# # Reordered start-up of the attention pipeline in the raw Bass pre-LN block kernel, with the first steps unrolled on PE, ScalarE, VectorE and GpSimd

A Trainium2 kernel in raw Bass, reviewed for correctness before it was run.

## The reference

~~~python
import numpy as np
import jax
import jax.numpy as jnp
def _softmax(x, axis=-1):
    return jax.nn.softmax(x, axis=axis)
def _gelu(x):
    return jax.nn.gelu(x, approximate=True)
def _silu(x):
    return jax.nn.silu(x)
def _sigmoid(x):
    return jax.nn.sigmoid(x)
def _layernorm(x, axis=-1, eps=1e-05):
    m = jnp.mean(x, axis=axis, keepdims=True)
    v = jnp.var(x, axis=axis, keepdims=True)
    return (x - m) / jnp.sqrt(v + eps)
def _scatter_add(tgt, idx, src, axis=0):
    return tgt.at[idx].add(src)
def _segment_sum(src, seg, n):
    return jax.ops.segment_sum(src, seg, n)
kernel_name = 'mk_seq_preln_d1_jaxref_r8_e4fd31'
def setup_inputs(seed: int=0):
    np.random.seed(seed)
    _w = jnp.asarray
    def _L0_attn_setup():
        import jax, jax.numpy as jnp
        import numpy as np
        HIDDEN = 256
        NUM_HEADS = 16
        HEAD_DIM = 128
        WINDOW = 128
        ROPE_THETA = 10000.0
        B, L = (1, 512)
        def _apply_rotary(x, cos, sin):
            d2 = x.shape[-1] // 2
            x1, x2 = (x[..., :d2], x[..., d2:])
            return jnp.concatenate([x1 * cos - x2 * sin, x2 * cos + x1 * sin], axis=-1)
        key = jax.random.key(seed)
        k0, k1, k2, k3, k4 = jax.random.split(key, 5)
        s = 1.0 / np.sqrt(HIDDEN)
        return {'hidden_states': jax.random.normal(k0, (B, L, HIDDEN), dtype=jnp.float32), 'wq': jax.random.normal(k1, (HIDDEN, NUM_HEADS * HEAD_DIM), dtype=jnp.float32) * s, 'wk': jax.random.normal(k2, (HIDDEN, NUM_HEADS * HEAD_DIM), dtype=jnp.float32) * s, 'wv': jax.random.normal(k3, (HIDDEN, NUM_HEADS * HEAD_DIM), dtype=jnp.float32) * s, 'wo': jax.random.normal(k4, (NUM_HEADS * HEAD_DIM, HIDDEN), dtype=jnp.float32) * s}
    _L0_attn_in = _L0_attn_setup()
    def _L0_ffn_setup():
        import jax, jax.numpy as jnp
        import numpy as np
        EPS = 1e-08
        def _bit_quant(w):
            scale = jnp.maximum(jnp.mean(jnp.abs(w)), EPS)
            w_ternary = jnp.clip(jnp.round(w / scale), -1.0, 1.0)
            return w + jax.lax.stop_gradient(w_ternary - w)
        key = jax.random.key(seed)
        k = jax.random.split(key, 5)
        emb, dff = (256, 1024)
        B, S = (4, 256)
        x = jax.random.normal(k[0], (B, S, emb), dtype=jnp.float32)
        w1 = jax.random.normal(k[1], (dff, emb), dtype=jnp.float32) * 0.02
        b1 = jax.random.normal(k[2], (dff,), dtype=jnp.float32) * 0.02
        w2 = jax.random.normal(k[3], (emb, dff), dtype=jnp.float32) * 0.02
        b2 = jax.random.normal(k[4], (emb,), dtype=jnp.float32) * 0.02
        return {'x': x, 'w1': w1, 'b1': b1, 'w2': w2, 'b2': b2}
    _L0_ffn_in = _L0_ffn_setup()
    _d = {'L0_attn_hidden_states': _L0_attn_in['hidden_states'], 'L0_attn_wq': _L0_attn_in['wq'], 'L0_attn_wk': _L0_attn_in['wk'], 'L0_attn_wv': _L0_attn_in['wv'], 'L0_attn_wo': _L0_attn_in['wo'], 'L0_ffn_w1': _L0_ffn_in['w1'], 'L0_ffn_b1': _L0_ffn_in['b1'], 'L0_ffn_w2': _L0_ffn_in['w2'], 'L0_ffn_b2': _L0_ffn_in['b2']}
    _x0 = _d['L0_attn_hidden_states']
    _d['L0_attn_hidden_states'] = jax.random.normal(jax.random.fold_in(jax.random.key(seed), 1), (1, 1024, 256), dtype=_x0.dtype)
    del _x0
    return _d
def reference(L0_attn_hidden_states, L0_attn_wq, L0_attn_wk, L0_attn_wv, L0_attn_wo, L0_ffn_w1, L0_ffn_b1, L0_ffn_w2, L0_ffn_b2):
    def _L0_attn_ref(hidden_states, wq, wk, wv, wo):
        import jax, jax.numpy as jnp
        import numpy as np
        HIDDEN = 256
        NUM_HEADS = 16
        HEAD_DIM = 128
        WINDOW = 128
        ROPE_THETA = 10000.0
        B, L = (1, 512)
        def _apply_rotary(x, cos, sin):
            d2 = x.shape[-1] // 2
            x1, x2 = (x[..., :d2], x[..., d2:])
            return jnp.concatenate([x1 * cos - x2 * sin, x2 * cos + x1 * sin], axis=-1)
        Bsz, Ln, _ = hidden_states.shape
        dtype = hidden_states.dtype
        scale = HEAD_DIM ** (-0.5)
        def split_heads(x):
            return x.reshape(Bsz, Ln, NUM_HEADS, HEAD_DIM).transpose(0, 2, 1, 3)
        q = split_heads(hidden_states @ wq)
        k = split_heads(hidden_states @ wk)
        v = split_heads(hidden_states @ wv)
        inv_freq = 1.0 / ROPE_THETA ** (jnp.arange(0, HEAD_DIM, 2, dtype=jnp.float32) / HEAD_DIM)
        pos = jnp.arange(Ln, dtype=jnp.float32)
        freqs = pos[:, None] * inv_freq[None, :]
        cos = jnp.cos(freqs).astype(dtype)
        sin = jnp.sin(freqs).astype(dtype)
        q = _apply_rotary(q, cos, sin)
        k = _apply_rotary(k, cos, sin)
        q_pos = jnp.arange(Ln)[:, None]
        k_pos = jnp.arange(Ln)[None, :]
        valid = (k_pos > q_pos - WINDOW) & (k_pos <= q_pos)
        neg = jnp.finfo(dtype).min
        attn = jnp.einsum('bhqd,bhkd->bhqk', q, k) * scale
        attn = jnp.where(valid, attn, neg)
        attn = jax.nn.softmax(attn, axis=-1)
        out = jnp.einsum('bhqk,bhkd->bhqd', attn, v)
        out = out.transpose(0, 2, 1, 3).reshape(Bsz, Ln, NUM_HEADS * HEAD_DIM)
        return out @ wo
    def _L0_ffn_ref(x, w1, b1, w2, b2):
        import jax, jax.numpy as jnp
        import numpy as np
        EPS = 1e-08
        def _bit_quant(w):
            scale = jnp.maximum(jnp.mean(jnp.abs(w)), EPS)
            w_ternary = jnp.clip(jnp.round(w / scale), -1.0, 1.0)
            return w + jax.lax.stop_gradient(w_ternary - w)
        w1q = _bit_quant(w1)
        w2q = _bit_quant(w2)
        h = jnp.einsum('bsd,fd->bsf', x, w1q) + b1
        h = jax.nn.gelu(h, approximate=False)
        return jnp.einsum('bsf,df->bsd', h, w2q) + b2
    x = L0_attn_hidden_states
    x = x + _L0_attn_ref(_layernorm(x, axis=-1), L0_attn_wq, L0_attn_wk, L0_attn_wv, L0_attn_wo)
    x = x + _L0_ffn_ref(_layernorm(x, axis=-1), L0_ffn_w1, L0_ffn_b1, L0_ffn_w2, L0_ffn_b2)
    return x
_drawn_inputs = setup_inputs
def setup_inputs(seed=0):
    import zlib
    import numpy as np
    out = dict(_drawn_inputs(seed))
    spreads = {}
    factors = {'L0_ffn_b1': 42.62, 'L0_ffn_b2': 64.0}
    for name, (base, spread) in spreads.items():
        noise = np.random.default_rng([zlib.crc32(name.encode()), seed]).standard_normal(out[name].shape)
        drawn = base * np.exp(spread * noise) if base else spread * noise
        out[name] = jnp.asarray(drawn.astype(out[name].dtype))
    for name, factor in factors.items():
        out[name] = (out[name] * factor).astype(out[name].dtype)
    return out
~~~

## The kernel before

This version passed the check below.

Parts that the change does not touch are left out, as marked.

~~~python
from contextlib import ExitStack
import concourse.bass as bass
from concourse import mybir
P = 128
ALU = mybir.AluOpType
ACT = mybir.ActivationFunctionType
AX = mybir.AxisListType
F32 = mybir.dt.float32
F32R = mybir.dt.float32r
BIG = 3.4028234663852886e38
def preln_block_kernel(nc, x, wq, wk, wv, wo, w1t, b1, w2t, b2, cos_t, sin_t, in_prev, mask_t, ident, out):
    T, D = x.shape
    HD = P
    HEADS = wq.shape[1] // HD
    PAIRS = HEADS // 2
    NT = T // P
    KD = D // P
    F = w1t.shape[1]
    NF = F // P
    HALF = T // 2
    SCALE = float(HD) ** -0.5
    EPS_LN = 1e-5
    EPS_Q = 1e-8
    NW = D * F
    CHUNKS = 4 * HEADS
    STEPS = 4 * HEADS
    assert T == 1024 and D == 256 and F == 1024
    with ExitStack() as ctx:
        def sb(name, shape, dt=F32):
            return ctx.enter_context(nc.sbuf_tensor(name, shape, dt))
        def bank(name):
            return ctx.enter_context(nc.psum_tensor(name, [P, 512], F32))
        def sem(name):
            return ctx.enter_context(nc.semaphore(name))
# ... lines 35 to 89 left out
        PR = [bank(f"PR{i}") for i in range(2)]
        SC = [bank(f"SC{i}") for i in range(2)]
        PT = bank("PT")
        OT = bank("OT")
        VO = [bank(f"VO{i}") for i in range(2)]
# ... lines 95 to 106 left out
        nothing_set = sem("nothing_set")
        no_prev_set = sem("no_prev_set")
        bn_done = sem("bn_done")
        aggr_done = sem("aggr_done")
# ... lines 111 to 124 left out
        sin_done = sem("sin_done")
        rot_done = sem("rot_done")
        rothi_done = sem("rothi_done")
        rotlo_done = sem("rotlo_done")
        scores_done = sem("scores_done")
        merged = sem("merged")
# ... lines 131 to 157 left out
        LP = STEPS - 8
# ... lines 159 to 163 left out
        def chunk(m):
# ... lines 165 to 167 left out
            return 2 * PAIRS - 2 + s // 2 % 2, 2 * (s // 4) + s % 2
        step_of = {step(n): n for n in range(STEPS)}
        chunk_of = {chunk(m): m for m in range(CHUNKS)}
        def fills(n):
            if n >= LP:
                e = 4 * PAIRS
# ... lines 174 to 182 left out
            return (("o", 4 * p + s - 7),) if p > 0 else ()
        in_banks = [("v", 0), ("v", 1)] + [f for n in range(STEPS) for f in fills(n)]
        in_banks += [("o", 4 * PAIRS - 2), ("o", 4 * PAIRS - 1)]
        o_at = {i: at for at, i in enumerate(i for kind, i in in_banks if kind == "o")}
        def before_in_bank(kind, i):
            at = in_banks.index((kind, i))
            earlier = [f for f in in_banks[:at] if f[1] % 2 == i % 2]
            return earlier[-1] if earlier else None
# ... lines 191 to 194 left out
        MEANS_AT = 20
        BELOW_AT = 25
        PIECES = 8
# ... lines 198 to 206 left out
        def _(sp):
# ... lines 208 to 213 left out
                    sp.dma_start(qk_raw[a][:, w], s[:, :, head * HD:(head + 1) * HD]).then_inc(qk_in[a], 16)
            def load_v(pair):
                s = wv.rearrange("(k p) n -> p k n", p=P)
                sp.dma_start(v_raw[:], s[:, :, pair * 2 * HD:(pair + 1) * 2 * HD]).then_inc(v_in, 16)
            def load_o(pair):
                s = wo[pair * 2 * HD:(pair + 1) * 2 * HD, :].rearrange("(a p) n -> p a n", p=P)
                sp.dma_start(o_raw[:], s).then_inc(o_in, 16)
            def load_table(half, table):
                hs = slice(half * HALF, (half + 1) * HALF)
                if table is cos_sb:
                    sp.dma_start(cos_sb[:, hs], cos_t[:, hs]).then_inc(cos_in[half], 16)
                else:
                    for to, fr in ((0, HD // 2), (HD // 2, 0)):
                        sp.dma_start(sin_sb[to:to + HD // 2, hs], sin_t[fr:fr + HD // 2, hs]).then_inc(sin_in[half], 16)
            def load_w12(i):
                if i < 4:
                    fs = slice(i * F // 4, (i + 1) * F // 4)
                    sp.dma_start(w1_raw[:].rearrange("p (k f) -> p k f", k=KD)[:, :, fs],
                                 w1t.rearrange("(k p) f -> p k f", p=P)[:, :, fs]).then_inc(w12_in, 16)
                else:
                    fs = slice((i - 4) * NF // 4, (i - 3) * NF // 4)
                    sp.dma_start(w2_raw[:].rearrange("p (f n) -> p f n", f=NF)[:, fs],
                                 w2t.rearrange("(f p) n -> p f n", p=P)[:, fs]).then_inc(w12_in, 16)
            def swap(m):
                sp.wait_ge(sin_done, m + 1)
                for to, fr in ((0, HD // 2), (HD // 2, 0)):
                    sp.dma_start(swapped[m % 2][to:to + HD // 2, :],
                                 by_sin[m % 2][fr:fr + HD // 2, :]).then_inc(swap_in[m % 2], 16)
            for i in range(2):
                sp.dma_start(xres[:, 2 * i:2 * i + 2], xv[:, 2 * i:2 * i + 2]).then_inc(x_in[i], 16)
            load_head(0)
            sp.dma_start(ident_sb[:], ident).then_inc(ident_in, 16)
            for i in range(2, 4):
                sp.dma_start(xres[:, 2 * i:2 * i + 2], xv[:, 2 * i:2 * i + 2]).then_inc(x_in[i], 16)
            load_table(0, sin_sb)
            load_v(0)
            load_table(0, cos_sb)
            load_table(1, sin_sb)
            load_head(1)
            load_table(1, cos_sb)
            sp.dma_start(in_prev_sb[:], in_prev).then_inc(mask_in, 16)
            sp.dma_start(mask_sb[:].rearrange("p b q -> p (b q)"), mask_t).then_inc(mask_in, 16)
            swap(0)
            swap(1)
            sp.wait_ge(qklo_done, 1)
            load_head(2)
            swap(2)
            swap(3)
            sp.wait_ge(vlo_done, 1)
            load_v(1)
            sp.wait_ge(qklo_done, 2)
            load_head(3)
            load_o(0)
            for n in range(STEPS - 4):
                p, s = n // 8, n % 8
                swap(n + 4)
                if 1 <= n <= 8:
                    load_w12(n - 1)
                if n == 10:
                    sp.dma_start(b1_sb[:], b1).then_inc(bias_in, 16)
                    sp.dma_start(b2_sb[:], b2.rearrange("(a d) -> a d", a=1).broadcast_to([P, D])).then_inc(bias_in, 16)
                if s == 3 and p < PAIRS - 2:
                    sp.wait_ge(qklo_done, 2 * p + 3)
                    load_head(2 * p + 4)
                if s == 7 and p < PAIRS - 2:
                    sp.wait_ge(qklo_done, 2 * p + 4)
                    load_head(2 * p + 5)
                if s == 5 and p < PAIRS - 2:
                    sp.wait_ge(vlo_done, p + 2)
                    load_v(p + 2)
                if s == 1 and p > 0:
                    sp.wait_ge(olo_done, p)
                    load_o(p)
            pieces = [(0, 2), (2, 4), (4, 6), (6, 7), (7, 8)]
            for t0, t1 in pieces:
                sp.wait_ge(fin_done, t1)
                sp.dma_start(ov[:, t0:t1], final[:, t0:t1]).then_inc(out_done, 16)
            sp.wait_ge(out_done, 16 * len(pieces))
        @block.tensor
        def _(pe):
            mm = nc.tensor.matmul
            def transpose_x(ln, half):
                banks = xt_banks[ln, half]
                if ln == 0 and half == 1:
                    pe.wait_ge(xt_lo_done, 2)
                if ln == 1 and half == 0:
                    pe.wait_ge(cos_done, CHUNKS)
                if ln == 1 and half == 1:
                    pe.wait_ge(pt_masked, STEPS)
                    pe.wait_ge(otlo_done, STEPS)
                for t in range(4):
                    pe.wait_ge(xn_ready, ln * NT + half * 4 + t + 1)
# ... lines 306 to 310 left out
            def keep_warm(bank, products):
                for _ in range(products):
                    mm(bank[:, 0:P], mean_ones[:], mean_ones[:], start=True, stop=True)
            def bank_free(kind, i):
                user = before_in_bank(kind, i)
                if user is not None:
                    pe.wait_ge(*((v_copied, user[1] + 1) if user[0] == "v" else (wo_added, o_at[user[1]] + 1)))
            def project(m, split=None):
                head, c = chunk(m)
                a = head % 2
# ... lines 321 to 349 left out
            def project_out(w):
# ... lines 351 to 364 left out
                last.then_inc(wo_done, 1)
            def scores(n):
                head, j = step(n)
                if j % 2 == 0:
                    pe.wait_ge(rotlo_done, chunk_of[head, j + 1] + 1)
                if n >= 2:
                    pe.wait_ge(exp_done, 2 * n - 2)
# ... lines 372 to 381 left out
            def transpose_probs(n):
# ... lines 383 to 389 left out
                last.then_inc(pt_done, 1)
            def weigh_v(n):
                head, j = step(n)
                a = head % 2
# ... lines 394 to 406 left out
            def means_of_abs():
                pe.wait_ge(abs_done, 8)
                pe.wait_ge(pt_masked, MEANS_AT - 1)
                mm(PT[:, 256:264], mean_ones[:], abs_sum[:].rearrange("p k i -> p (k i)"),
                   start=True, stop=True).then_inc(mean_done, 1)
            def fill(n):
                for kind, i in fills(n):
                    (project_v if kind == "v" else project_out)(i)
            def ffn1(k):
                half, f = k // NF, k % NF
                if k == 0:
                    pe.wait_ge(tern_done, 4)
                if k in (2, 3):
                    pe.wait_ge(exp_done, 2 * STEPS)
                if k >= 4:
                    pe.wait_ge(glo_done, k - 3)
                if k in (10, 11):
                    pe.wait_ge(fin_done, k - 7)
                for kd in range(KD):
                    if f == 0:
                        pe.wait_ge(xt_lo_done, (2 + half) * KD + kd + 1)
                    for p_, xt in enumerate((xT_lo, xT_hi)):
                        last = mm(hb[k % 4][:], w1_sb[:, kd, f * P:(f + 1) * P],
                                  xt[:, kd, half * HALF:(half + 1) * HALF],
                                  start=(kd == 0 and p_ == 0), stop=(kd == KD - 1 and p_ == 1))
                last.then_inc(h_done, 1)
            def ffn2(g):
                tiles = (2 * g, 2 * g + 1)
                if g == 0:
                    pe.wait_ge(tern_done, 8)
                    pe.wait_ge(wo_added, 4 * PAIRS)
                if g == 2:
                    pe.wait_ge(fin_done, 2)
                if g == 3:
                    pe.wait_ge(xt_lo_done, 4 * KD)
                for f in range(NF):
                    if g % 2 == 0 or f == NF - 1:
                        pe.wait_ge(glo_done, (g // 2) * NF + f + 1)
                    for t in tiles:
                        for p_, gt in enumerate((gT_lo, gT_hi)):
                            last = mm(yb[t][:, 0:256], gt[:, f, t * P:(t + 1) * P], w2_sb[:, f],
                                      start=(f == 0 and p_ == 0), stop=(f == NF - 1 and p_ == 1))
                        if f == NF - 1:
                            last.then_inc(y_done, 1)
            pe.wait_ge(consts_set, 1)
            keep_warm(VO[0], 13)
            pe.wait_ge(ident_in, 16)
            transpose_x(0, 0)
            keep_warm(VO[0], 7)
            project(0, 0)
            project(1)
            project_v(0)
            project_v(1)
            transpose_x(0, 1)
            project(2, KD)
            for n in range(STEPS):
                scores(n)
                if n == 0:
                    project(3)
                    fill(0)
                if n == MEANS_AT:
                    means_of_abs()
                if n > 0:
                    transpose_probs(n - 1)
                if n + 4 < CHUNKS:
                    project(n + 4)
                if n == STEPS - 1:
                    transpose_x(1, 0)
                if n > 0:
                    fill(n)
                    weigh_v(n - 1)
            ffn1(0)
            ffn1(1)
            transpose_probs(STEPS - 1)
            ffn1(2)
            weigh_v(STEPS - 1)
            ffn1(3)
            project_out(4 * PAIRS - 2)
            ffn1(4)
            project_out(4 * PAIRS - 1)
            for k in range(5, NF):
                ffn1(k)
            ffn2(0)
            transpose_x(1, 1)
            ffn2(1)
            for k in range(NF, 2 * NF):
                ffn1(k)
            ffn2(2)
            ffn2(3)
        @block.scalar
        def _(act):
            copy = nc.scalar.copy
            def xt_hi(ln, half):
                banks = xt_banks[ln, half]
                for kd in range(KD):
                    act.wait_ge(xt_ready, ln * 4 + half * 2 + kd + 1)
                    copy(xT_hi[:, kd, half * HALF:(half + 1) * HALF], banks[kd][:]).then_inc(xt_hi_done, 1)
            def qkhi(head):
                a = head % 2
                act.wait_ge(qk_in[a], 32 * (head // 2 + 1))
                if head >= 2:
                    act.wait_ge(proj_done, 4 * (head - 1))
                copy(qk_hi[a][:], qk_raw[a][:]).then_inc(qkhi_done, 1)
            def vhi(pair):
                act.wait_ge(v_in, 16 * (pair + 1))
                if pair > 0:
                    act.wait_ge(v_done, 4 * pair)
                copy(v_hi[:], v_raw[:]).then_inc(vhi_done, 1)
            def ohi(pair):
                act.wait_ge(o_in, 16 * (pair + 1))
                if pair > 1:
                    act.wait_ge(wo_done, 4 * (pair - 1))
                copy(o_hi[pair % 2][:], o_raw[:]).then_inc(ohi_done, 1)
            def rothi(m):
                head, c = chunk(m)
                act.wait_ge(rot_done, m + 1)
                copy(rot_hi(head, c % 2)[:, half_of(c)], turn[m % 4][:]).then_inc(rothi_done, 1)
            def exps(n):
                act.wait_ge(negmax_done, n + 1)
                for i in range(2):
                    nc.scalar.activation(probs[n % 2][:, i], SC[n % 2][:, i * 256 + P:(i + 1) * 256], ACT.Exp,
                                         bias=negmax[:, n % 2, i:i + 1],
                                         accum_out=rowsum[:, n % 2, i:i + 1]).then_inc(exp_done, 1)
            def scale_probs(n):
                act.wait_ge(rinv_done, n + 1)
                for i in range(2):
                    last = nc.scalar.activation(probs[n % 2][:, i], probs[n % 2][:, i], ACT.Copy,
                                                scale=rinv[:, n % 2, i:i + 1])
                last.then_inc(scaled, 1)
            def copy_v(v):
                c = v % 4
                act.wait_ge(v_done, v + 1)
                copy(v_sb[:, 2 * c:2 * c + 2], VO[v % 2][:].rearrange("p (t n) -> p t n", t=2)).then_inc(v_copied, 1)
            def ot_hi(n):
                head, j = step(n)
                act.wait_ge(pv_done, n + 1)
                copy(oT_hi(head)[:, 2 * j * P:(2 * j + 2) * P], ot_bank(n)[:, 0:256]).then_inc(othi_done, 1)
            def abs_sums(i):
                act.wait_ge(w12_in, 16 * 8)
                raw, dest = piece(i // 4, i % 4)
                nc.scalar.activation(dest, raw, ACT.Abs,
                                     accum_out=abs_sum[:, i // 4, i % 4:i % 4 + 1]).then_inc(abs_done, 1)
            def gelu(k):
                act.wait_ge(h_done, k + 1)
                nc.scalar.activation(hb[k % 4][:], hb[k % 4][:], ACT.Gelu,
                                     bias=b1_sb[:, k % NF:k % NF + 1]).then_inc(gelu_done, 1)
            def ghi(k):
                hs = slice((k // NF) * HALF, (k // NF + 1) * HALF)
                act.wait_ge(gelu_done, k + 1)
                copy(gT_hi[:, k % NF, hs], hb[k % 4][:]).then_inc(ghi_done[1], 1)
            nc.scalar.preload_act_table(ACT.Exp)
            qkhi(0)
            xt_hi(0, 0)
            vhi(0)
            qkhi(1)
            copy_v(0)
            xt_hi(0, 1)
            rothi(0)
            rothi(1)
            copy_v(1)
            for n in range(STEPS):
                p, s = n // 8, n % 8
                if n >= 2:
                    ot_hi(n - 2)
                if n == STEPS - 1:
                    xt_hi(1, 0)
                exps(n)
                if n == STEPS - 1:
                    ot_hi(n - 1)
                    nc.scalar.preload_act_table(ACT.Gelu)
                if n > 0:
                    for kind, i in fills(n - 1):
                        if kind == "v":
                            copy_v(i)
                scale_probs(n)
                if n == 0:
                    rothi(2)
                if n + 3 < CHUNKS:
                    rothi(n + 3)
                if s == 1 and p < PAIRS - 1:
                    qkhi(2 * p + 2)
                if s == 3 and p < PAIRS - 1:
                    vhi(p + 1)
                if s == (4 if p == PAIRS - 2 else 5) and p < PAIRS - 1:
                    qkhi(2 * p + 3)
                if s == 7 and p < PAIRS - 1:
                    ohi(p)
                if s == 2 and p == PAIRS - 1:
                    ohi(p)
                if 10 <= n < 18:
                    abs_sums(n - 10)
            act.wait_ge(bias_in, 32)
            for k in range(2 * NF):
                gelu(k)
                if k == 1:
                    ot_hi(STEPS - 1)
                if k % 2 == 1:
                    ghi(k)
                if k == NF - 1:
                    xt_hi(1, 1)
        @block.vector
        def _(dve):
            tt = nc.vector.tensor_tensor
            def tile_stats(ln, t):
                if ln == 0:
                    dve.wait_ge(x_in[t // 2], 16)
                else:
                    dve.wait_ge(wo_added, max(o_at[4 * PAIRS - 8 + t // 2], o_at[4 * PAIRS - 4 + t // 2]) + 1)
                nc.vector.bn_stats(stats[:, t], xres[:, t]).then_inc(bn_done, 1)
            def moments(ln, half):
                hs = slice(half * 4, half * 4 + 4)
                for t in range(half * 4, half * 4 + 4):
                    dve.wait_ge(bn_done, ln * NT + t + 1)
                    nc.vector.bn_aggr(mv[:, t], stats[:, t]).then_inc(aggr_done, 1)
                dve.wait_ge(aggr_done, ln * NT + half * 4 + 4)
                nc.vector.tensor_scalar(var_eps[:, hs], mv[:, hs, 1], EPS_LN, None, ALU.add).then_inc(var_ready, 1)
            def normalise(ln, half):
                dve.wait_ge(rstd_ready, 2 * ln + half + 1)
                for t in range(half * 4, half * 4 + 4):
                    nc.vector.tensor_scalar(xnorm[:, t], xres[:, t], mv[:, t, 0:1], rstd[:, t:t + 1],
                                            ALU.subtract, ALU.mult).then_inc(xn_ready, 1)
            def xt_lo(ln, half):
                banks = xt_banks[ln, half]
                hs = slice(half * HALF, (half + 1) * HALF)
# ... lines 631 to 634 left out
            def times_table(dest, m, table):
# ... lines 636 to 639 left out
                return tt(dest[:], PR[m % 2][:], table[:, half_of(c)], ALU.mult)
            def times_sin(m):
                dve.wait_ge(proj_done, m + 1)
                if m >= 2:
                    dve.wait_ge(rot_done, m - 1)
                times_table(by_sin[m % 2], m, sin_sb).then_inc(sin_done, 1)
            def times_cos(m):
                if m >= 4:
                    dve.wait_ge(rotlo_done, m - 3)
                times_table(turn[m % 4], m, cos_sb).then_inc(cos_done, 1)
            def rotate(m):
                dve.wait_ge(swap_in[m % 2], 32 * (m // 2 + 1))
                dve.wait_ge(cos_done, m + 1)
                tt(turn[m % 4][:], turn[m % 4][:], swapped[m % 2][:], ALU.add).then_inc(rot_done, 1)
            def rotlo(m):
                head, c = chunk(m)
                dve.wait_ge(rothi_done, m + 1)
                tt(rot_lo(head, c % 2)[:, half_of(c)], turn[m % 4][:], rot_hi(head, c % 2)[:, half_of(c)].bitcast(F32),
                   ALU.subtract).then_inc(rotlo_done, 1)
            def merge(n):
                j = step(n)[1]
                dve.wait_ge(scores_done, n + 1)
# ... lines 662 to 669 left out
                nc.vector.tensor_reduce(negmax[:, n % 2], sc[:, :, 1], AX.X, ALU.max,
                                        negate=True).then_inc(negmax_done, 1)
            def inverse_sum(n):
                dve.wait_ge(exp_done, 2 * n + 2)
                nc.vector.reciprocal(rinv[:, n % 2], rowsum[:, n % 2]).then_inc(rinv_done, 1)
            def mask_pt(n):
                dve.wait_ge(pt_done, n + 1)
                if n > 0:
                    dve.wait_ge(pv_done, n)
                tt(probsT[:], PT[:, 0:256].rearrange("p (i q) -> p i q", i=2).unsqueeze(2).broadcast_to([P, 2, 2, P]),
                   mask_sb[:].unsqueeze(1).broadcast_to([P, 2, 2, P]), ALU.mult).then_inc(pt_masked, 1)
            def ot_lo(n):
                head, j = step(n)
                dve.wait_ge(othi_done, n + 1)
# ... lines 684 to 693 left out
                    nc.vector.tensor_reduce(mean_abs[:, k:k + 1], PT[:, 256 + 4 * k:260 + 4 * k], AX.X,
                                            ALU.add).then_inc(mean_read, 1)
            def thresholds():
                dve.wait_ge(mean_read, 2)
                nc.vector.tensor_scalar(thr[:, :, 0], mean_abs[:], EPS_Q, 0.5, ALU.max, ALU.mult)
                nc.vector.tensor_scalar(thr[:, :, 1], mean_abs[:], EPS_Q, -0.5, ALU.max, ALU.mult).then_inc(thr_done, 1)
            def ternary(i):
                raw, dest = piece(i // 4, i % 4)
                dve.wait_ge(below_done, i + 1)
                if i == 0:
                    dve.wait_ge(thr_done, 1)
                nc.vector.scalar_tensor_tensor(dest, raw, thr[:, i // 4, 0:1], dest.bitcast(F32), ALU.is_gt,
                                               ALU.subtract).then_inc(tern_done, 1)
            def ghi(k):
                hs = slice((k // NF) * HALF, (k // NF + 1) * HALF)
                dve.wait_ge(gelu_done, k + 1)
                nc.vector.tensor_copy(gT_hi[:, k % NF, hs], hb[k % 4][:]).then_inc(ghi_done[0], 1)
            def glo(k):
                hs = slice((k // NF) * HALF, (k // NF + 1) * HALF)
                dve.wait_ge(ghi_done[k % 2], k // 2 + 1)
                tt(gT_lo[:, k % NF, hs], hb[k % 4][:], gT_hi[:, k % NF, hs].bitcast(F32),
                   ALU.subtract).then_inc(glo_done, 1)
            def finish(t):
                dve.wait_ge(b2_added, t + 1)
                dve.wait_ge(y_done, t + 1)
                tt(final[:, t], yb[t][:, 0:256], xres[:, t], ALU.add).then_inc(fin_done, 1)
            nc.vector.memset(mean_ones[:], 1.0 / NW)
            nc.vector.memset(minus_half[:], -0.5).then_inc(consts_set, 1)
            for t in range(4):
                tile_stats(0, t)
            moments(0, 0)
            normalise(0, 0)
            tile_stats(0, 4)
            tile_stats(0, 5)
            xt_lo(0, 0)
            tile_stats(0, 6)
            tile_stats(0, 7)
            moments(0, 1)
            dve.wait_ge(sin_in[0], 32)
            times_sin(0)
            dve.wait_ge(cos_in[0], 16)
            times_cos(0)
            times_sin(1)
            times_cos(1)
            normalise(0, 1)
            rotate(0)
            rotate(1)
            xt_lo(0, 1)
            rotlo(0)
            rotlo(1)
            dve.wait_ge(nothing_set, 1)
            dve.wait_ge(mask_in, 32)
            nc.vector.copy_predicated(no_prev[:], in_prev_sb[:], nothing[:]).then_inc(no_prev_set, 1)
            dve.wait_ge(sin_in[1], 32)
            times_sin(2)
            dve.wait_ge(cos_in[1], 16)
            times_cos(2)
            dve.wait_ge(no_prev_set, 1)
            for n in range(STEPS):
                if n == STEPS - 2:
                    add_out(4 * PAIRS - 3)
                    tile_stats(1, 2)
                    tile_stats(1, 3)
                    moments(1, 0)
                if n == STEPS - 1:
                    ot_lo(n - 2)
                merge(n)
                if n > 0:
                    mask_pt(n - 1)
                if n == MEANS_AT:
                    mean_sums()
                if 1 < n < STEPS - 1:
                    ot_lo(n - 2)
                if n == 0:
                    times_sin(3)
                    times_cos(3)
                if n == STEPS - 2:
                    normalise(1, 0)
                if n + 4 < CHUNKS:
                    times_sin(n + 4)
                inverse_sum(n)
                if n + 4 < CHUNKS:
                    times_cos(n + 4)
                if n <= LP + 4:
                    for kind, w in fills(n - 1):
                        if kind == "o" and n > 0:
                            add_out(w)
                if n == LP + 4:
                    add_out(4 * PAIRS - 7)
                if n == STEPS - 3:
                    add_out(4 * PAIRS - 4)
                    tile_stats(1, 0)
                    tile_stats(1, 1)
                if n == STEPS - 2:
                    add_out(4 * PAIRS - 6)
                if n == MEANS_AT:
                    thresholds()
                i = (n - BELOW_AT - 1) // 2
                if n > BELOW_AT and (n - BELOW_AT) % 2 == 1 and i < PIECES:
                    ternary(i)
            xt_lo(1, 0)
            add_out(4 * PAIRS - 5)
            ot_lo(STEPS - 2)
            mask_pt(STEPS - 1)
            ghi(0)
            glo(0)
            ot_lo(STEPS - 1)
            glo(1)
            add_out(4 * PAIRS - 2)
            ghi(2)
            glo(2)
            glo(3)
            tile_stats(1, 4)
            tile_stats(1, 5)
            add_out(4 * PAIRS - 1)
            tile_stats(1, 6)
            tile_stats(1, 7)
            moments(1, 1)
            ghi(4)
            glo(4)
            normalise(1, 1)
            glo(5)
            ghi(6)
            glo(6)
            glo(7)
            xt_lo(1, 1)
            for t in range(4):
                finish(t)
            for k in range(NF, 2 * NF, 2):
                ghi(k)
                glo(k)
                glo(k + 1)
            for t in range(4, NT):
                finish(t)
        @block.gpsimd
        def _(pool):
            tt = nc.gpsimd.tensor_tensor
            def rsqrt(ln, half):
                hs = slice(half * 4, half * 4 + 4)
                pool.wait_ge(var_ready, 2 * ln + half + 1)
                tt(rstd[:, hs], var_eps[:, hs], minus_half[:, hs], ALU.pow).then_inc(rstd_ready, 1)
            def qklo(head):
                a = head % 2
                pool.wait_ge(qkhi_done, head + 1)
                tt(qk_lo[a][:], qk_raw[a][:], qk_hi[a][:].bitcast(F32), ALU.subtract).then_inc(qklo_done, 1)
            def vlo(pair):
                pool.wait_ge(vhi_done, pair + 1)
                tt(v_lo[:], v_raw[:], v_hi[:].bitcast(F32), ALU.subtract).then_inc(vlo_done, 1)
            def olo(pair):
                pool.wait_ge(ohi_done, pair + 1)
                tt(o_lo[pair % 2][:], o_raw[:], o_hi[pair % 2][:].bitcast(F32), ALU.subtract).then_inc(olo_done, 1)
            def rotate(m):
                pool.wait_ge(swap_in[m % 2], 32 * (m // 2 + 1))
                pool.wait_ge(cos_done, m + 1)
                tt(turn[m % 4][:], turn[m % 4][:], swapped[m % 2][:], ALU.add).then_inc(rot_done, 1)
            def rotlo(m):
                head, c = chunk(m)
                pool.wait_ge(rothi_done, m + 1)
                tt(rot_lo(head, c % 2)[:, half_of(c)], turn[m % 4][:], rot_hi(head, c % 2)[:, half_of(c)].bitcast(F32),
                   ALU.subtract).then_inc(rotlo_done, 1)
            def below(i):
                raw, dest = piece(i // 4, i % 4)
                if i == 0:
                    pool.wait_ge(thr_done, 1)
                nc.gpsimd.tensor_scalar(dest, raw, thr[:, i // 4, 1:2], None, ALU.is_lt).then_inc(below_done, 1)
            nc.gpsimd.memset(nothing[:], -BIG)
            nc.gpsimd.memset(no_prev[:], 0.0).then_inc(nothing_set, 1)
            pool.wait_ge(consts_set, 1)
            rsqrt(0, 0)
            pool.wait_ge(xn_ready, 4)
            qklo(0)
            vlo(0)
            rsqrt(0, 1)
            pool.wait_ge(rot_done, 2)
            qklo(1)
            rotate(2)
            pool.wait_ge(rotlo_done, 2)
            for n in range(STEPS - 2):
                p, s = n // 8, n % 8
                rotlo(n + 2)
                if n + 3 < CHUNKS:
                    rotate(n + 3)
                if s == 2 and p < PAIRS - 1:
                    qklo(2 * p + 2)
                if s == 4 and p < PAIRS - 1:
                    vlo(p + 1)
                if s == (5 if p == PAIRS - 2 else 6) and p < PAIRS - 1:
                    qklo(2 * p + 3)
                if s == 0 and p > 0:
                    olo(p - 1)
                if s == 3 and p == PAIRS - 1:
                    olo(p)
                if n >= BELOW_AT and (n - BELOW_AT) % 2 == 0 and (n - BELOW_AT) // 2 < PIECES:
                    below((n - BELOW_AT) // 2)
            rsqrt(1, 0)
            pool.wait_ge(bias_in, 32)
            for half in range(2):
                if half == 1:
                    rsqrt(1, 1)
                pool.wait_ge(xn_ready, NT + 4 * half + 4)
                for t in range(4 * half, 4 * half + 4):
                    tt(xres[:, t], xres[:, t], b2_sb[:], ALU.add).then_inc(b2_added, 1)
def tables(T, HD):
    import numpy as np
    inv_freq = (np.float32(1.0) / np.power(np.float32(10000.0), np.arange(0, HD, 2, dtype=np.float32) / np.float32(HD))).astype(np.float32)
    freqs = np.arange(T, dtype=np.float32)[:, None] * inv_freq[None, :]
    c, s = np.cos(freqs).astype(np.float32).T, np.sin(freqs).astype(np.float32).T
    q = np.arange(HD)[:, None]
    k = np.arange(HD)[None, :]
    prev = k > q
    mask_t = np.concatenate([prev.T, ~prev.T], 1)
    return {"cos_t": np.concatenate([c, c], 0), "sin_t": np.concatenate([-s, s], 0),
            "in_prev": prev.astype(np.int32), "mask_t": mask_t.astype(np.float32), "ident": np.eye(HD, dtype=np.float32)}
def kernel(L0_attn_hidden_states, L0_attn_wq, L0_attn_wk, L0_attn_wv, L0_attn_wo, L0_ffn_w1, L0_ffn_b1, L0_ffn_w2,
           L0_ffn_b2):
    import numpy as np
    import concourse.bacc as bacc
    from concourse.bass_utils import run_bass_kernel_spmd as run
    x = np.asarray(L0_attn_hidden_states)
    arrays = {"x": x[0], "wq": L0_attn_wq, "wk": L0_attn_wk, "wv": L0_attn_wv, "wo": L0_attn_wo,
# ... lines 914 to 917 left out
    args = {k: nc.dram_tensor(f"in_{k}", v.shape, mybir.dt.from_np(v.dtype), kind="ExternalInput").ap()
            for k, v in arrays.items()}
    out = nc.dram_tensor("out_y", x[0].shape, F32, kind="ExternalOutput").ap()
# ... lines 921 to 924 left out
~~~

## The change

The change shortens the ramp before the attention loop reaches steady state. The second half of the first layer norm is transposed earlier, the projections of head 0 are finished before the first scores, and steps 0 and 1 (0 to 2 on VectorE) are written out by hand with a tighter interleaving. VectorE takes over `rotate(3)` and `rotlo(3)` while GpSimd does `rotate(2)`, `rotlo(2)` and `rotate(4)`, so that the rotary work of the first chunks runs on two engines. From there the loops continue as before.

~~~diff
--- before.py
+++ after.py
@@ -252,14 +252,12 @@
             load_head(1)
             load_table(1, cos_sb)
             sp.dma_start(in_prev_sb[:], in_prev).then_inc(mask_in, 16)
             sp.dma_start(mask_sb[:].rearrange("p b q -> p (b q)"), mask_t).then_inc(mask_in, 16)
-            swap(0)
-            swap(1)
+            for m in range(4):
+                swap(m)
             sp.wait_ge(qklo_done, 1)
             load_head(2)
-            swap(2)
-            swap(3)
             sp.wait_ge(vlo_done, 1)
             load_v(1)
             sp.wait_ge(qklo_done, 2)
             load_head(3)
@@ -454,28 +452,32 @@
             transpose_x(0, 0)
             keep_warm(VO[0], 7)
             project(0, 0)
             project(1)
+            transpose_x(0, 1)
             project_v(0)
             project_v(1)
-            transpose_x(0, 1)
             project(2, KD)
-            for n in range(STEPS):
+            project(3)
+            scores(0)
+            scores(1)
+            fill(0)
+            project(4)
+            transpose_probs(0)
+            fill(1)
+            weigh_v(0)
+            project(5)
+            for n in range(2, STEPS):
                 scores(n)
-                if n == 0:
-                    project(3)
-                    fill(0)
                 if n == MEANS_AT:
                     means_of_abs()
-                if n > 0:
-                    transpose_probs(n - 1)
+                transpose_probs(n - 1)
                 if n + 4 < CHUNKS:
                     project(n + 4)
                 if n == STEPS - 1:
                     transpose_x(1, 0)
-                if n > 0:
-                    fill(n)
-                    weigh_v(n - 1)
+                fill(n)
+                weigh_v(n - 1)
             ffn1(0)
             ffn1(1)
             transpose_probs(STEPS - 1)
             ffn1(2)
@@ -557,31 +559,36 @@
             nc.scalar.preload_act_table(ACT.Exp)
             qkhi(0)
             xt_hi(0, 0)
             vhi(0)
+            xt_hi(0, 1)
             qkhi(1)
             copy_v(0)
-            xt_hi(0, 1)
             rothi(0)
             rothi(1)
             copy_v(1)
-            for n in range(STEPS):
+            exps(0)
+            scale_probs(0)
+            rothi(2)
+            exps(1)
+            rothi(3)
+            copy_v(2)
+            scale_probs(1)
+            rothi(4)
+            qkhi(2)
+            for n in range(2, STEPS):
                 p, s = n // 8, n % 8
-                if n >= 2:
-                    ot_hi(n - 2)
+                ot_hi(n - 2)
                 if n == STEPS - 1:
                     xt_hi(1, 0)
                 exps(n)
                 if n == STEPS - 1:
                     ot_hi(n - 1)
                     nc.scalar.preload_act_table(ACT.Gelu)
-                if n > 0:
-                    for kind, i in fills(n - 1):
-                        if kind == "v":
-                            copy_v(i)
+                for kind, i in fills(n - 1):
+                    if kind == "v":
+                        copy_v(i)
                 scale_probs(n)
-                if n == 0:
-                    rothi(2)
                 if n + 3 < CHUNKS:
                     rothi(n + 3)
                 if s == 1 and p < PAIRS - 1:
                     qkhi(2 * p + 2)
@@ -732,42 +739,58 @@
             dve.wait_ge(sin_in[0], 32)
             times_sin(0)
             dve.wait_ge(cos_in[0], 16)
             times_cos(0)
+            normalise(0, 1)
             times_sin(1)
             times_cos(1)
-            normalise(0, 1)
+            xt_lo(0, 1)
             rotate(0)
             rotate(1)
-            xt_lo(0, 1)
-            rotlo(0)
-            rotlo(1)
             dve.wait_ge(nothing_set, 1)
             dve.wait_ge(mask_in, 32)
             nc.vector.copy_predicated(no_prev[:], in_prev_sb[:], nothing[:]).then_inc(no_prev_set, 1)
+            rotlo(0)
+            rotlo(1)
             dve.wait_ge(sin_in[1], 32)
             times_sin(2)
+            times_sin(3)
+            dve.wait_ge(no_prev_set, 1)
+            merge(0)
             dve.wait_ge(cos_in[1], 16)
             times_cos(2)
-            dve.wait_ge(no_prev_set, 1)
-            for n in range(STEPS):
+            merge(1)
+            inverse_sum(0)
+            times_cos(3)
+            dve.wait_ge(rot_done, 3)
+            rotate(3)
+            mask_pt(0)
+            times_sin(4)
+            inverse_sum(1)
+            times_cos(4)
+            rotlo(3)
+            times_sin(5)
+            merge(2)
+            mask_pt(1)
+            ot_lo(0)
+            times_cos(5)
+            inverse_sum(2)
+            times_sin(6)
+            times_cos(6)
+            for n in range(3, STEPS):
                 if n == STEPS - 2:
                     add_out(4 * PAIRS - 3)
                     tile_stats(1, 2)
                     tile_stats(1, 3)
                     moments(1, 0)
                 if n == STEPS - 1:
                     ot_lo(n - 2)
                 merge(n)
-                if n > 0:
-                    mask_pt(n - 1)
+                mask_pt(n - 1)
                 if n == MEANS_AT:
                     mean_sums()
-                if 1 < n < STEPS - 1:
+                if n < STEPS - 1:
                     ot_lo(n - 2)
-                if n == 0:
-                    times_sin(3)
-                    times_cos(3)
                 if n == STEPS - 2:
                     normalise(1, 0)
                 if n + 4 < CHUNKS:
                     times_sin(n + 4)
@@ -775,9 +798,9 @@
                 if n + 4 < CHUNKS:
                     times_cos(n + 4)
                 if n <= LP + 4:
                     for kind, w in fills(n - 1):
-                        if kind == "o" and n > 0:
+                        if kind == "o":
                             add_out(w)
                 if n == LP + 4:
                     add_out(4 * PAIRS - 7)
                 if n == STEPS - 3:
@@ -861,15 +884,15 @@
             pool.wait_ge(consts_set, 1)
             rsqrt(0, 0)
             pool.wait_ge(xn_ready, 4)
             qklo(0)
+            rsqrt(0, 1)
             vlo(0)
-            rsqrt(0, 1)
-            pool.wait_ge(rot_done, 2)
             qklo(1)
             rotate(2)
-            pool.wait_ge(rotlo_done, 2)
-            for n in range(STEPS - 2):
+            rotlo(2)
+            rotate(4)
+            for n in range(2, STEPS - 2):
                 p, s = n // 8, n % 8
                 rotlo(n + 2)
                 if n + 3 < CHUNKS:
                     rotate(n + 3)
~~~

## The check

The check is the build for the chip, then a run in the instruction-level simulator with its race detector on. The run must end, and the outputs must be finite and agree with the reference within bounds. The ways it can end:

A. it passes
B. a data race: two accesses to the same memory (SBUF, PSUM or DRAM) that nothing orders, a PSUM bank conflict among them
C. a semaphore race: a wait that different increments can meet, or an increment or clear that is not ordered with a wait and can change what the wait sees
D. deadlock or hang: instructions wait on each other for ever, whether the build finds the cycle, the simulator stops, or the run times out
E. NaN or inf turns up in an output or on the way
F. wrong values: finite, but they differ from the reference by more than the check allows
G. a read of memory that was never written or still holds another tile's data, or an access out of bounds
H. the build refuses the kernel: no space, an operand or instruction that the hardware rules do not allow, or a check of the builder such as low-precision accumulation
I. the chip stops the program with an error

## The review, before the run

**Coverage.** The unrolled VectorE code holds merges 0–2, masks 0–1, `ot_lo(0)`, sines 2–6, cosines 2–6 and inverse sums 0–2. The old trips 0–2 plus their prologue issued the same set. ScalarE keeps `rothi(0..4)`, `copy_v(0..2)` and `qkhi(2)`; `copy_v(3)` comes from `fills(1)` in trip 2, if the hidden `fills` gives v2 and v3 to steps 0 and 1. GpSimd and VectorE together cover every rotate and rotlo once.

**Deadlock.** No cycle found.
- `swap(2)` and `swap(3)` need `times_sin(2)` and `times_sin(3)`, hence `project(2)` and `project(3)`. PE now issues both before `scores(0)`.
- `transpose_x(0, 1)` needs `normalise(0, 1)`, which needs `rsqrt(0, 1)`. That now precedes `vlo(0)` and depends on nothing later.
- `rotate(3)` waits for `rot_done` 3. This comes from GpSimd's `rotate(2)`, fed by `swap(2)` and `times_cos(2)`, both earlier.
- `mask_pt(0)` needs `scale_probs(0)`, which needs `inverse_sum(0)`, earlier on VectorE.
- `ot_lo(0)` needs `rothi(4)`, then `rotate(4)`, `cos_done` 5 and `swap(4)`. None of these needs anything VectorE issues later.

**Buffers.**
- `by_sin` and `swapped` are guarded by `dve.wait_ge(rot_done, m - 1)`, which also orders successive swaps on one `swap_in`.
- PR banks: each sine still precedes its cosine, so `cos_done` is still a valid release.
- SC banks: `scores(2)` waits `exp_done` 2.
- VO banks: `fill(0)` and `fill(1)` go through `bank_free`, and `copy_v(0)` and `copy_v(1)` precede `exps(0)`.
- `turn[2]`: `times_cos(6)` waits only `rotlo_done` 3, which VectorE's own 0, 1, 3 could supply. The earlier `merge(2)` needs `scores(2)` and four increments, and any four include GpSimd's `rotlo(2)`. So this is safe.
- Numerics and shapes are unchanged.

**`rot_done`, now shared by alternating engines.** `rotate(2)` waits `cos_done` 3, and `times_cos(2)` follows `rotate(0)` and `rotate(1)` on VectorE. `rotate(3)` has the explicit `dve.wait_ge(rot_done, 3)`. `rotate(4)` waits `cos_done` 5, and `times_cos(4)` follows `rotate(3)`. These increments are totally ordered.

**`rotlo_done`, the least trusted place.** The old code had VectorE add 0 and 1, and GpSimd waited `rotlo_done` 2 before adding the rest. Now the sources are VectorE 0, 1, 3 and GpSimd 2, 4, 5 onward.
- `rotlo(2)` follows 0 and 1 through `rothi(2)`, `exps(0)`, `merge(0)`.
- `rotlo(3)` waits only `rothi_done` 4, so it is not ordered with `rotlo(2)`.
- `rotlo(4)` waits only `rothi_done` 5. `rothi(4)` needs `rinv_done` 2 and `rot_done` 5.
- `rotate(4)` needs `cos_done` 5 and `swap(4)`. Their VectorE sources, `inverse_sum(1)`, `times_cos(4)` and `times_sin(4)`, all precede `rotlo(3)` in program order. Nothing makes `rotlo(4)` wait for `rotlo(3)`.

PE then runs `scores(2)`, which is j = 2 of head 0: `pe.wait_ge(rotlo_done, chunk_of[head, j + 1] + 1)`, a wait for 4. It can be met by {0, 1, 2, 3} or by {0, 1, 2, 4}. In the second case the low part of chunk 3 may be unwritten when PE reads it.

By timing, `rotlo(3)` follows `times_cos(4)` directly, while `rotlo(4)` still needs a GpSimd add and a ScalarE copy. The simulated values should therefore be right, but the order rests on speed alone. Elsewhere the kernel keeps counters unambiguous, as with the split `ghi_done[0]` and `ghi_done[1]`. Later waits are safe: `scores(4)` wants 6, and `rotlo(6)` follows `times_cos(6)`, which is after `rotlo(3)`.

A separate semaphore for VectorE's rotlo, or a wait ordering `rotlo(4)` after `rotlo(3)`, would close it. The remaining doubt is whether the detector judges possible orders or only the observed one.

Chances: A 0.28, B 0.07, C 0.56, D 0.04, E 0.01, F 0.02, G 0.01, H 0.01, I 0.00.

Forecast: C

## The result

The version failed with a semaphore race.

~~~text
SemaphoreRace: Pool (I-5412) increments semaphore 140:rotlo_done from 4 to 5 and is not ordered after PE (I-522)'s wait for it >= 4, which can be met by DVE (I-4174) (incremented it to 4) and also by this update: on hardware the wait may pass after either.
~~~

## The repair

A later version passed the same check. Against the failing version:

~~~diff
--- before.py
+++ after.py
@@ -885,18 +885,19 @@
             rsqrt(0, 0)
             pool.wait_ge(xn_ready, 4)
             qklo(0)
             rsqrt(0, 1)
             vlo(0)
             qklo(1)
             rotate(2)
             rotlo(2)
             rotate(4)
+            pool.wait_ge(rotlo_done, 4)
             for n in range(2, STEPS - 2):
                 p, s = n // 8, n % 8
                 rotlo(n + 2)
                 if n + 3 < CHUNKS:
                     rotate(n + 3)
                 if s == 2 and p < PAIRS - 1:
                     qklo(2 * p + 2)
                 if s == 4 and p < PAIRS - 1:
                     vlo(p + 1)
~~~

## Why

The fault is one counter, `rotlo_done`, fed by two engines with no order between two of their increments. After the change VectorE runs `rotlo(0)`, `rotlo(1)` and `rotlo(3)`. GpSimd runs `rotlo(2)`, and its loop starts at `for n in range(2, STEPS - 2):`, so the first trip runs `rotlo(n + 2)` as `rotlo(4)`.

The message can be counted out. VectorE adds only three increments, so the one that took the counter to 4 is `rotlo(3)`, after 0, 1 and GpSimd's 2. The next GpSimd increment, 4 to 5, is `rotlo(4)`. The PE wait for at least 4 is `pe.wait_ge(rotlo_done, chunk_of[head, j + 1] + 1)` for chunk 3. It fits `scores(2)`, though part of the step mapping is left out.

In that run VectorE's increment came first. The tool objects because this is not forced. `rotlo(3)` and `rotlo(4)` each wait on `rothi_done`, for 4 and for 5. `rothi(4)` needs `rinv_done` 2 and `rot_done` 5. `rotate(4)` needs `cos_done` 5 and both swaps of chunk 4. The VectorE instructions behind these, `rotate(3)`, `inverse_sum(1)`, `times_sin(4)` and `times_cos(4)` among them, all stand before `rotlo(3)`. So GpSimd can reach `rotlo(4)` without `rotlo(3)` having finished.

A count of 4 may then mean {0, 1, 2, 3} or {0, 1, 2, 4}. In the second case PE goes on although the low part of chunk 3 may not be written.

The old code did not have this gap. VectorE added only 0 and 1, and GpSimd held `pool.wait_ge(rotlo_done, 2)` before adding any of its own. The change removed that wait and gave VectorE a third, later increment. Losing the wait does no harm for 0 and 1: `rotlo(2)` needs `rothi(2)`, which stands after `exps(0)`, and that needs `merge(0)`, which follows `rotlo(1)` on VectorE. What was missing is a replacement that covers `rotlo(3)`.

The repair is the single line `pool.wait_ge(rotlo_done, 4)` between `rotate(4)` and the loop. GpSimd's own `rotlo(4)` stands after it, so only 0, 1, 2 and 3 can meet it. The counter can therefore reach 5 only after `rotlo(3)` has completed, and a count of 4 names exactly the first four chunks.

This cures the order of events; it does not merely quiet the check. It adds no cycle: `rotlo(3)` depends on GpSimd's `rotate(2)` through `dve.wait_ge(rot_done, 3)`, which precedes the wait, and on nothing after it. The repaired version passed. No other line differs between the two versions.

The evidence does not settle whether the failing version's output would have been right. In the reported order `rotlo(3)` came first, but the run ended with the race and no comparison is shown.

## On a chip

The code permits harm: if `rotlo(4)` completed before `rotlo(3)`, PE could read the low part of chunk 3 before it is written, giving wrong scores with no wait in the printed code left to catch it. The Trainium skill's page "Trainium Architecture — The Big Picture" states that engines run in parallel and synchronise only through semaphores, so nothing but a semaphore wait would hold PE back. No chip run is shown; `rotlo(3)` directly follows `times_cos(4)` on VectorE, while `rotlo(4)` still needs a GpSimd add and a ScalarE copy, so the bad order looks unlikely.

## The review in hindsight

The review was right, and it named both the cause and the letter. The deciding step was listing the sources of `rotlo_done` by engine and asking which sets of four can meet the wait: "It can be met by {0, 1, 2, 3} or by {0, 1, 2, 4}." Behind it stood the check that every VectorE source of `rotate(4)` and `rothi(4)` precedes `rotlo(3)`, which showed that no indirect chain orders the two.

Its second suggested remedy, "a wait ordering `rotlo(4)` after `rotlo(3)`", is the repair that was made.

Its open doubt, "whether the detector judges possible orders or only the observed one", is answered by the message: VectorE had in fact incremented first, and the tool still objected. No real flaw shows in the argument.

## What to carry to other kernels

When work that feeds one semaphore is moved from one engine to another, list every increment with its engine and, for each wait, every set of increments that can reach its count. Two sets point to a semaphore race, even when the run shown takes the right order, unless an earlier wait already makes sure of every increment in one of them (as `merge(2)` does here for the wait for 3 in `times_cos(6)`). A removed wait may have been what kept two engines' increments apart, so look for what replaces it; a wait on the same counter before the second engine's next increment can restore a single meaning for the count.
